# A change to a kernel

A Trainium2 kernel in raw Bass. Each change is traced through the code before it is run; then its result is given, and at the end why.

## The inputs

From the reference program:

~~~python
kernel_name = 'mk_recurrent_d2_jaxref_r8_0a98ec'
~~~

The reference program's inputs, by name, type and shape:

~~~text
L0_attn_x: float32 [4, 512, 256]
L0_attn_wq: float32 [256, 2048]
L0_attn_wk: float32 [256, 512]
L0_attn_wv: float32 [256, 64]
L0_attn_wo: float32 [256, 256]
L0_ffn_w_gate_up: float32 [2048, 256]
L0_ffn_w_proj: float32 [256, 1024]
L1_attn_Wq: float32 [256, 256]
L1_attn_bq: float32 [256]
L1_attn_Wk: float32 [256, 256]
L1_attn_bk: float32 [256]
L1_attn_Wv: float32 [256, 256]
L1_attn_bv: float32 [256]
L1_attn_Wo: float32 [256, 256]
L1_attn_bo: float32 [256]
L1_ffn_W0: float32 [1024, 256]
L1_ffn_bias0: float32 [1024]
L1_ffn_W1: float32 [256, 1024]
L1_ffn_bias1: float32 [256]
~~~

## The kernel

This version passes the check below. Parts that the changes do not touch are left out, as marked.

~~~python
import numpy as np
import concourse.bass as bass
from concourse import mybir
from contextlib import ExitStack
F32 = mybir.dt.float32
F32R = mybir.dt.float32r
BF16 = mybir.dt.bfloat16
F16 = mybir.dt.float16
ALU = mybir.AluOpType
ACT = mybir.ActivationFunctionType
AX = mybir.AxisListType
P = 128
B, SEQ, DIM = 4, 512, 256
TT = SEQ // P
DC = DIM // P
EPS = 1e-5
NH, NKV, DQK, DV = 16, 4, 128, 16
REP = NH // NKV
WIN, FRONT = 64, 32
SCALE0 = 1.0 / float(np.sqrt(np.float32(DQK)))
QT = 32
NT = P // QT
SPAN = WIN + QT
NWIN = (TT - 1) * NT
MASKED = -1e30
SLOT = 32
DVE1 = DV + 1
HID = 1024
HC = HID // P
GS = 64
EPS_RMS = float(np.finfo(np.float32).eps)
HD = 16
GH = 4
NG = NH // GH
# ... lines 35 to 48 stand in the diff
    def __init__(self, sem, per):
        self.sem, self.per = sem, per
    def at(self, b, count):
        return b * self.per + count
def misc_jobs(b):
    jobs = []
    for s in range(NKV * TT):
        jobs += [("rope", r) for r in rope_at(s)] + ffn_at(b, s) + ([("ot", 0)] if s == OT_UNIT else [])
        if b == 0 and s in TURN_UNITS:
            jobs += [("wt", 2 * TURN_UNITS.index(s) + k) for k in range(2)]
    jobs += [("proj", 0), ("proj", 1), ("ot", 1), ("wo0", 0), ("wo0", 1), ("proj", 2), ("proj", 3)]
    jobs += [("xh", 0), ("wo0", 2), ("wo0", 3), ("xh", 1), ("v1", 0)] + [("qk", j) for j in range(4)] + [("v1", 1)]
    jobs += [("dup", i) for i in range(HC)] + [("mt", 0)] + [("down", t) for t in range(TT)]
    jobs += [("mt", g) for g in range(1, NG)]
    return jobs
def misc_order():
    front = [("xt", 0, c) for c in range(DC)] + [("rope", r) for r in range(5)]
    order = [(0, name) for name in front + [("v0",)]]
    for b in range(B):
        following = [(b + 1, name) for name in front] if b + 1 < B else []
        order += [(b, name) for name in misc_jobs(b)] + following + [(b, ("wo1", t)) for t in range(TT)]
        order += [(b + 1, ("v0",))] if b + 1 < B else []
    return order
PLACED = {"xt": (2, 0), "xh": (3, 0), "qk": (1, 2, 3, 4), "v1": (5, 0), "dup": (2, 2, 2, 2, 3, 4, 2, 3), "down": (4, 1, 2, 3), "mt": (2, 2, 3, 2)}
LENT = {("rope", 1): 3, ("rope", 2): 4, ("wo1", 1): 3, ("wo1", 2): 4, ("wo1", 3): 5, ("proj", 2): 4, ("proj", 3): 5, ("wo0", 2): 0, ("wo0", 3): 6}
def misc_banks(order):
    bank, turn = {}, 0
    for b, name in order:
        if name[0] in PLACED:
            bank[b, name] = PLACED[name[0]][name[-1] % len(PLACED[name[0]])]
            if name == ("xt", 0, 0):
                turn = 1
        elif name in LENT:
            bank[b, name] = LENT[name]
        else:
            bank[b, name] = turn % 3
            turn += 1
    before, last = {}, {}
    for job in order:
        before[job] = last.get(bank[job])
        last[bank[job]] = job
    return bank, before
OT_UNIT = NKV * TT - 1
FFN_FIRST = [0, 0, 0, 2, 1, 1, 2, 2, 2, 1, 1, 1, 1, 2, 0, 0]
PREPARED = {1: 2, 3: 3, 6: 4, 8: 5}
TERN_FIRST = {0: 1, 3: 2, 5: 3, 8: 4, 10: 5}
TERN_SECOND = {1: 1, 4: 2, 6: 3, 9: 4, 11: 5}
SPLIT_AT = {13: ((0, 0),), 14: ((0, 1), (1, 0)), 15: ((1, 1),)}
TURN_UNITS = (2, 7, 12)
FFN_LATER = [0, 0, 2, 2, 0, 0, 2, 2, 0, 0, 2, 2, 2, 1, 1, 0]
def ffn_at(b, s):
    per_unit = FFN_LATER if b else FFN_FIRST
    n = sum(per_unit[:s])
    return [(("gate", "up")[k % 2], k // 2) for k in range(n, n + per_unit[s])]
def rope_at(s):
    g, t = s // TT, s % TT
    if g + 1 >= NKV:
        return []
    return [5 * (g + 1) + i for i in ((0, 1), (2, 3), (4,), ())[t]]
def build(nc, A, out):
    ctx = ExitStack()
    with ctx:
        def sb(name, shape, dt=F32):
            return ctx.enter_context(nc.sbuf_tensor(name, shape, dt))
        def sem(name):
            return ctx.enter_context(nc.semaphore(name))
        def sig(name, per):
            return Signal(sem(name), per)
        wrope = sb("wrope", [P, 5, DC, DQK])
        wv_sb = sb("wv_sb", [P, DC, NKV * DV])
        wo0_sb = sb("wo0_sb", [P, 2, DIM])
        wguT = sb("wguT", [P, DC, 2 * HID], F32R)
        wpT = sb("wpT", [P, HC, DIM])
        w1q_sb = sb("w1q_sb", [P, DC, DIM])
        w1k_sb = sb("w1k_sb", [P, DC, DIM])
        w1v_sb = sb("w1v_sb", [P, DC, DIM])
        wo1_sb = sb("wo1_sb", [P, 2, DIM])
        w0T = sb("w0T", [P, 3, DC, HID], BF16)
        w1T = sb("w1T", [P, 3, HC, DIM], BF16)
        bqk_sb = sb("bqk_sb", [P, 7])
        b0_sb = sb("b0_sb", [P, HC])
        bv_bc = sb("bv_bc", [P, DIM])
        bo_bc = sb("bo_bc", [P, DIM])
        b1_bc = sb("b1_bc", [P, DIM])
        cos_sb = sb("cos_sb", [P, SEQ])
        sin_sb = sb("sin_sb", [P, SEQ])
        mask_first = sb("mask_first", [P, NT, P])
        mask_rest = sb("mask_rest", [P, P])
        ident = sb("ident", [P, P])
        identb = sb("identb", [P, P], BF16)
        ones1 = sb("ones1", [P, 1])
        warm = sb("warm", [P, 1])
        X = sb("X", [P, 2, TT, DIM])
        xnT = sb("xnT", [P, DC, SEQ])
        xnT_hi = sb("xnT_hi", [P, DC, SEQ], F32R)
        xnT_lo = sb("xnT_lo", [P, DC, SEQ], F32R)
        stats = sb("stats", [P, TT, 6])
        meanvar = sb("meanvar", [P, TT, 2])
        rstd = sb("rstd", [P, TT])
        newton = sb("newton", [P, 3, TT])
        H = sb("H", [P, HC, SEQ])
        th = sb("th", [P, 2, SEQ])
        H16 = H[:, :, :].bitcast(F16)
        V0 = sb("V0", [P, TT, NKV * DVE1])
        VW = sb("VW", [P, NWIN, NKV * DVE1])
        V1 = sb("V1", [P, TT, NH, DVE1])
        o_turned = sb("o_turned", [P, SEQ])
# ... lines 156 to 160 left out
        mx1 = sb("mx1", [P, 2, 4 * GH])
        nm1 = sb("nm1", [P, 2, 4 * GH])
# ... lines 163 to 188 left out
        Tn = cut(4096, 2, HD, GH * (S16 // 2))
# ... lines 190 to 194 left out
        mr = cut(6656, 2, P)[0:4 * GH].bitcast(F32R)
# ... lines 196 to 221 left out
        bank = [ctx.enter_context(nc.psum_tensor(f"bank{i}", [P, 512], F32)) for i in range(8)]
        s_bank, t_bank, o_bank, m_bank = bank[0:2], bank[2:4], bank[4], bank[5:8]
        order = misc_order()
        at = {job: n for n, job in enumerate(order)}
        bank_of, before = misc_banks(order)
# ... lines 227 to 231 left out
        def scores_bank(m):
            return first_ring[m % 6] if m < FIRST else s_ring[(m - FIRST) % 3]
        def scores_column(m):
            i = m % (4 * GH)
            hp, t = (i % GH // 2, i // GH) if m < FIRST else (i // 8, i // 2 % 4)
# ... lines 237 to 239 left out
        def turned_bank(n):
            if n < WIDE_FROM:
                return t_ring[ring_slot(n) % 4]
            return last_ring[(n - WIDE_FROM) % 6]
        misc_full = sem("misc_full")
        L0S, L1S = NKV * TT, 4 * NH
        s_full = sig("s_full", L0S + L1S)
        L0T = NKV * TT
        t_full = sig("t_full", L0T + L1S)
# ... lines 249 to 301 left out
        mx1_done = sig("mx1_done", 4 * NH)
# ... lines 303 to 305 left out
        p1_ready = sig("p1_ready", 4 * NH)
# ... lines 307 to 316 left out
        def released(name):
            kind, n = name[0], name[-1]
            return {
                "xt": lambda: [(xlo_ready, n + 1)],
                "xh": lambda: [(xnT_ready, DC + n + 1)],
# ... lines 322 to 329 left out
                "qk": lambda: [(lo_ready, n + 1)] + ([((qf_ready, kf_ready)[n], 1)] if n < 2 else []),
                "v1": lambda: [(v1_ready, n + 1)],
                "dup": lambda: [(gelu_done, n + 1)],
                "mt": lambda: [(mrlo_ready, n + 1)],
                "down": lambda: [(e_ready, n + 1)],
# ... lines 335 to 357 left out
        def deal(eng, b, g, pars):
            half = g // 2
            eng.wait_ge(spilled[half].sem, spilled[half].at(b, N_SPILL * 16))
            for par in pars:
                for dup in range(2):
                    rows = slice(par * HALF + dup * 2 * HD, par * HALF + (dup + 1) * 2 * HD)
                    for dst, which in ((Qp, 0), (Kp, 1 + dup)):
# ... lines 365 to 373 left out
        def _(sp):
# ... lines 375 to 448 left out
            for b in range(B):
# ... lines 450 to 473 left out
                for g in range(1, NG):
                    if g >= 2:
                        sp.wait_ge(t_full.sem, t_full.at(b, L0T + 4 * GH * (g - 1)))
# ... lines 477 to 553 left out
        def _(act):
# ... lines 555 to 596 left out
            def xnT_half(b, h):
                misc_wait(act, b, ("xh", h))
                src = misc(b, ("xh", h))[:, :].rearrange("p (c n) -> p c n", c=DC)
                nc.scalar.activation(xnT[:, :, h * 256:(h + 1) * 256], src, ACT.Copy).then_inc(xnT_ready.sem, 1)
            def xnT_copies(b):
                for c in range(DC):
                    name = ("xt", 0, c)
# ... lines 604 to 606 left out
                for c in range(DC):
                    nc.scalar.activation(xnT_hi[:, c, :], misc(b, ("xt", 0, c))[:, :], ACT.Copy)\
# ... lines 609 to 643 left out
            def high_part(b, j):
                misc_wait(act, b, ("qk", j))
                src = misc(b, ("qk", j))[:, :]
# ... lines 647 to 652 left out
            def first_queries(b):
                src = misc(b, ("qk", 0))[:, :].rearrange("p (q s) -> p q s", s=S16)
# ... lines 655 to 662 left out
            for b in range(B):
# ... lines 664 to 703 left out
                for i in range(HC):
                    if i == DEAL_GELU:
                        deal(act, b, 1, range(1, 2))
                    misc_wait(act, b, ("dup", i))
                    nc.scalar.activation(H16[:, i, 0:SEQ], misc(b, ("dup", i))[:, :], ACT.Gelu,
                                         bias=b0_sb[:, i:i + 1]).then_inc(gelu_done.sem, 1)
                def max_high(g):
                    misc_wait(act, b, ("mt", g))
                    nc.scalar.activation(mr[:, 0, :], misc(b, ("mt", g))[0:4 * GH, 0:P], ACT.Copy)\
# ... lines 713 to 725 left out
                for g in range(NG):
                    for i in range(4 * GH):
                        n = 4 * GH * g + i
                        act.wait_ge(t_full.sem, t_full.at(b, L0T + n + 1))
                        nc.scalar.activation(P1[:, n % 8, :], turned_bank(n)[:, :], ACT.Exp, scale=SCALE1)\
                            .then_inc(p1_ready.sem, 1)
# ... lines 732 to 736 left out
        def _(pe):
# ... lines 738 to 750 left out
            def turn_rows(b):
                for c in range(DC):
                    name = ("xt", 0, c)
# ... lines 754 to 760 left out
            def turn_half(b, h):
                name = ("xh", h)
# ... lines 763 to 788 left out
            def scores0(b, u):
# ... lines 790 to 796 left out
                elif b:
                    pe.wait_ge(mx1_done.sem, mx1_done.at(b, 0))
                    pe.wait_ge(p1_ready.sem, p1_ready.at(b, 0))
# ... lines 800 to 805 left out
            def turn_probs0(b, u):
# ... lines 807 to 809 left out
                elif b:
                    pe.wait_ge(p1_ready.sem, p1_ready.at(b, 0))
# ... lines 812 to 853 left out
            for b in range(B):
# ... lines 855 to 919 left out
                def qk_half(j, h):
                    w = (w1q_sb, w1k_sb)[j % 2]
                    if h == 0:
                        misc_take(pe, b, ("qk", j))
                    cols = slice(h * 256, (h + 1) * 256)
                    for c in range(DC):
                        mm = nc.tensor.matmul(misc(b, ("qk", j))[:, cols], w[:, c, (j // 2) * P:(j // 2 + 1) * P],
                                              xnT[:, c, cols], start=(c == 0), stop=(c == DC - 1))
                    if h == 1:
                        misc_done(mm, ("qk", j))
                def values1(j, t):
                    if t == 0:
                        misc_take(pe, b, ("v1", j))
                    tok = (2 * j + t) * P
                    for c in range(DC):
                        mm = nc.tensor.matmul(misc(b, ("v1", j))[:, t * DIM:(t + 1) * DIM],
                                              xnT[:, c, tok:tok + P], w1v_sb[:, c, :],
                                              start=(c == 0), stop=(c == DC - 1))
                    if t == 1:
                        misc_done(mm, ("v1", j))
                pe.wait_ge(xnT_ready.sem, xnT_ready.at(b, DC + 1))
                for j in range(4):
                    qk_half(j, 0)
                values1(0, 0)
                turn_half(b, 1)
                values1(0, 1)
                pe.wait_ge(xnT_ready.sem, xnT_ready.at(b, DC + 2))
                for j in range(4):
                    qk_half(j, 1)
                values1(1, 0)
                values1(1, 1)
                if b == 0:
                    pe.wait_ge(f_part, 4)
                    pe.wait_ge(f_part_act, 4)
                def up1_job(i):
                    name = ("dup", i)
                    misc_take(pe, b, name)
                    if i == 0:
                        pe.wait_ge(x16_ready.sem, x16_ready.at(b, DC))
                    elif i == 4:
                        pe.wait_ge(mx1_done.sem, mx1_done.at(b, 11))
                    elif i == 5:
                        pe.wait_ge(mx1_done.sem, mx1_done.at(b, 12))
                    for n, (k, c) in enumerate((k, c) for k in range(3) for c in range(DC)):
                        mm = nc.tensor.matmul(misc(b, name)[:, :], w0T[:, k, c, i * P:(i + 1) * P],
                                              x16[:, c, :], start=(n == 0), stop=(n == 3 * DC - 1))
                    misc_done(mm, name)
                def scores_first(m):
                    h, t = m % GH, m // GH
                    if m >= 6:
                        pe.wait_ge(mx1_done.sem, mx1_done.at(b, m - 5))
                    elif m >= 4:
                        pe.wait_ge(lo_ready.sem, lo_ready.at(b, m - 1))
                    elif m == 3:
                        pe.wait_ge(v1_ready.sem, v1_ready.at(b, 2))
                    elif m == 2:
                        pe.wait_ge(lo_ready.sem, lo_ready.at(b, 1))
                    elif m == 0:
                        pe.wait_ge(v1_ready.sem, v1_ready.at(b, 1))
                    if m == 0:
                        pe.wait_ge(qf_ready.sem, qf_ready.at(b, 1))
                        pe.wait_ge(kf_ready.sem, kf_ready.at(b, 1))
                    rows = slice(h * ROWS, (h + 1) * ROWS)
                    nc.tensor.matmul(scores_bank(m)[:, :], Q_first[rows, t * P:(t + 1) * P], K_first[rows, :],
                                     start=True, stop=True).then_inc(s_full.sem, 1)
                def scores1(m):
                    g, i = m // (4 * GH), m % (4 * GH)
                    hp, t, par = i // 8, i // 2 % 4, i % 2
                    pe.wait_ge(mx1_done.sem, mx1_done.at(b, m - 2 if m >= FIRST + 2 else m - 3))
                    rows = slice(par * HALF, (par + 1) * HALF)
                    nc.tensor.matmul(scores_bank(m)[:, :], Qp[rows, 2 * g + hp, t * P:(t + 1) * P],
                                     Kp[rows, 2 * g + hp, :], start=True, stop=True)\
                        .then_inc(s_full.sem, 1)
                def scores_ahead(m):
                    if m % (4 * GH) == 0:
                        g = m // (4 * GH)
                        pe.wait_ge(dealt[g].sem, dealt[g].at(b, N_DEAL * 16))
                    scores1(m)
                    scores1(m + 1)
                def turn_max(g):
# ... lines 1000 to 1006 stand in the diff
                    keys = slice(k * P, (k + 1) * P)
                    for par in range(2):
                        n = 4 * GH * g + GH * k + 2 * hp + par
                        slot = ring_slot(n) - 4
                        if n >= WIDE_FROM + 6:
                            pe.wait_ge(p1_ready.sem, p1_ready.at(b, n - 5))
                        elif n >= WIDE_FROM:
                            k3, in_t = divmod(n - WIDE_FROM, 2)
                            if in_t:
                                pe.wait_ge(p1_ready.sem, p1_ready.at(b, WIDE_FROM - 2 + k3))
                            else:
                                pe.wait_ge(mx1_done.sem, mx1_done.at(b, 4 * NH - 2 + k3))
                        elif slot < 0:
                            pe.wait_ge(e_ready.sem, e_ready.at(b, n + 1))
                        elif slot == MT_SLOTS[0]:
                            pe.wait_ge(mrlo_ready.sem, mrlo_ready.at(b, 2))
                        elif slot == MT_SLOTS[1] + 1:
                            pe.wait_ge(mrlo_ready.sem, mrlo_ready.at(b, 3))
                        else:
                            earlier = slot - (slot > MT_SLOTS[0]) - (slot > MT_SLOTS[1] + 1)
                            pe.wait_ge(p1_ready.sem, p1_ready.at(b, earlier + 1))
                        rows = slice(par * HALF, (par + 1) * HALF)
                        nc.tensor.matmul(turned_bank(n)[:, :], Kp[rows, 2 * g + hp, keys], Qp[rows, 2 * g + hp, :],
                                         start=True, stop=False)
                    for par in range(2):
                        n = 4 * GH * g + GH * k + 2 * hp + par
                        rows = slice(par * HALF, (par + 1) * HALF)
                        nc.tensor.matmul(turned_bank(n)[:, :], mones[rows, :], mrow[g % 2][rows, hp, :],
                                         start=False, stop=True).then_inc(t_full.sem, 1)
                def attend1(g, k):
                    pe.wait_ge(p1_ready.sem, p1_ready.at(b, 4 * GH * g + GH * (k + 1)))
                    if k == 0:
                        pe.wait_ge(o_step.sem, o_step.at(b, 3 * (NKV + g - 1) + 1))
                    for h in range(GH):
                        n = 4 * GH * g + GH * k + h
                        mm = nc.tensor.matmul(o_bank[h * SLOT:h * SLOT + DVE1, :], V1[:, k, GH * g + h, :],
                                              P1[:, n % 8, :], start=(k == 0), stop=(k == TT - 1))
                    if k == TT - 1:
                        mm.then_inc(o_full.sem, 1)
                def down(t):
                    name = ("down", t)
                    misc_take(pe, b, name)
                    if t == 1:
                        pe.wait_ge(mx1_done.sem, mx1_done.at(b, FIRST))
                    for n in range(3 * HC):
                        i, part = n // 3, n % 3
                        if t == 0 and part == 0:
                            pe.wait_ge(gelu_done.sem, gelu_done.at(b, i + 1))
                        mm = nc.tensor.matmul(misc(b, name)[:, 0:DIM], H16[:, i, t * P:(t + 1) * P],
                                              w1T[:, part, i, :], start=(n == 0), stop=(n == 3 * HC - 1))
                    misc_done(mm, name)
                for t in range(TT):
                    for h in range(GH):
                        scores_first(GH * t + h)
                    up1_job(t)
                up1_job(4)
                up1_job(5)
                scores_ahead(FIRST)
                up1_job(6)
                scores_ahead(FIRST + 2)
                up1_job(7)
                turn_max(0)
                if b == 0:
                    pe.wait_ge(f_part_pool, 4)
# ... lines 1071 to 1077 stand in the diff
                    for k in range(TT):
                        for hp in range(2):
                            n = 4 * GH * g + GH * k + 2 * hp
                            scores_turned(g, k, hp)
                            if n + LEAD < 4 * NH:
                                scores_ahead(n + LEAD)
                            if (k, hp) == (1, 0) and g + 1 < NG:
                                turn_max(g + 1)
                        if k or g:
                            attend1(g if k else g - 1, (k - 1) % TT)
                if b + 1 < B:
                    turn_rows(b + 1)
                attend1(NG - 1, TT - 1)
                if b + 1 < B:
                    front(b + 1)
                pe.wait_ge(y_ready.sem, y_ready.at(b, 2))
                for t in range(TT):
                    rows = slice(t * P, (t + 1) * P)
                    token_rows(b, ("wo1", t), lambda c: Y[:, c, rows], lambda c: wo1_sb[:, c, :], 2)
                if b + 1 < B:
                    values0(b + 1)
        @block.vector
        def _(dve):
            nc.vector.memset(mones[:, :].bitcast(F32), 0.0).then_inc(const_set, 1)
            dve.wait_ge(const_set, 1)
            for par in range(2):
                nc.vector.memset(mones[par * HALF:par * HALF + 2, :].bitcast(F32), 1.0).then_inc(const_set, 1)
            nc.vector.memset(ones1[:, :], 1.0).then_inc(const_set, 1)
            nc.vector.memset(V0[:, :, :].rearrange("p t (g d) -> p t g d", d=DVE1)[:, :, :, DV:DVE1], 1.0)\
                .then_inc(const_set, 1)
            nc.vector.memset(V1[:, :, :, HD:DVE1], 1.0).then_inc(const_set, 1)
            nc.vector.memset(o_bank[:, :], 0.0).then_inc(const_set, 1)
            def scales(n):
                i = TERN_ORDER[n]
                dve.wait_ge(tern_act, 3 * n + 3)
                nc.vector.tensor_reduce(tsum[i], grouped(tern_a[n % 2]), AX.X, ALU.add).then_inc(tern_scaled, 1)
                dve.wait_ge(tern_scaled, 3 * n + 1)
                nc.vector.tensor_scalar(tscl[i], tsum[i], 1.0 / GS, 1e-8, ALU.mult, ALU.max).then_inc(tern_scaled, 1)
                dve.wait_ge(tern_scaled, 3 * n + 2)
                nc.vector.tensor_scalar(tthr[i], tscl[i], 257.0 / 512.0, None, ALU.mult).then_inc(tern_scaled, 1)
                dve.wait_ge(tern_scaled, 3 * n + 3)
            def quantise(n, k):
                i, w, a, s = TERN_ORDER[n], tern_w[n % 2], tern_a[n % 2], tern_s[n % 2]
                if k:
                    dve.wait_ge(tern_step, 4 * n + k)
                if k == 0:
                    op = nc.vector.tensor_tensor(grouped(a), grouped(a), spread(tthr[i]), ALU.is_gt)
                elif k == 1:
                    op = nc.vector.tensor_tensor(a, a, s, ALU.mult)
                elif k == 2:
                    op = nc.vector.tensor_tensor(grouped(a), grouped(a), spread(tscl[i]), ALU.mult)
                elif k == 3:
                    op = nc.vector.tensor_tensor(a, a, w, ALU.subtract)
                else:
                    op = nc.vector.tensor_tensor(tern_q[:, i * PIECE:(i + 1) * PIECE], w, a, ALU.add)
                op.then_inc(tern_ready if k == 4 else tern_step, 1)
            def split_ffn1(n, k):
                parts = ffn1_parts(n)
                dve.wait_ge(f_part_act, 2 * n + k + 1)
                if k == 1:
                    dve.wait_ge(f_part, 2 * n + 1)
                nc.vector.tensor_tensor((fraw[n], parts[:, 2, :])[k], fraw[n], parts[:, k, :], ALU.subtract)\
                    .then_inc(f_part, 1)
            def rsqrt(src, scale, eps, signal, b, base, tiles=slice(0, TT)):
                v, h, a = (newton[:, n, tiles] for n in range(3))
                y, ints = rstd[:, tiles], lambda ap: ap.bitcast(mybir.dt.int32)
                chain = [
                    lambda: nc.vector.tensor_scalar(v, src, scale, eps, ALU.mult, ALU.add),
                    lambda: nc.vector.tensor_scalar(h, v, -0.5, None, ALU.mult),
                    lambda: nc.vector.tensor_scalar(ints(y), ints(v), 1, None, ALU.arith_shift_right),
                    lambda: nc.vector.tensor_scalar(ints(y), ints(y), -1.0, float(0x5F3759DF), ALU.mult, ALU.add),
                ] + 3 * [
                    lambda: nc.vector.tensor_tensor(a, y, y, ALU.mult),
                    lambda: nc.vector.tensor_tensor(a, a, h, ALU.mult),
                    lambda: nc.vector.scalar_tensor_tensor(out=y, in0=a, scalar=1.5, in1=y,
                                                           op0=ALU.add, op1=ALU.mult),
                ]
                assert len(chain) == RSQRT
                for n, link in enumerate(chain):
                    link().then_inc(signal.sem, 1)
# ... lines 1158 to 1181 left out
            def low_rows(b):
                for c in range(DC):
                    misc_wait(dve, b, ("xt", 0, c))
                    dve.wait_ge(xhi_ready.sem, xhi_ready.at(b, c + 1))
                    nc.vector.tensor_tensor(xnT_lo[:, c, :], misc(b, ("xt", 0, c))[:, :], xnT_hi[:, c, :],
# ... lines 1187 to 1238 left out
            def outputs1(b, g):
                v = turn_outputs(b, NKV + g)[:, :, 0:HD].rearrange("p (k s) d -> p k s d", k=2)
                dst = Tn[:, :, :, g * 8:(g + 1) * 8].rearrange("p k d s -> p k s d")
                r = rden[:, :].rearrange("p (k s) -> p k s", k=2).unsqueeze(3)\
                    .broadcast_to([P, 2, S16 // 2, HD])
                nc.vector.tensor_tensor(dst, v, r, ALU.mult).then_inc(o_step.sem, 1)
# ... lines 1245 to 1268 left out
            for b in range(B):
# ... lines 1270 to 1296 left out
                    if t == 0:
                        rsqrt(src[:, DIM:DIM + TT], 1.0 / HID, 4 * EPS_RMS, fr_step, b, 0)
                    nc.vector.tensor_scalar(F[:, t, :], src[:, 0:DIM], rstd[:, t:t + 1], None, ALU.mult)\
                        .then_inc(f_ready.sem, 1)
                def gated_attention(t):
                    misc_wait(dve, b, ("wo0", t))
                    dve.wait_ge(g_ready.sem, g_ready.at(b, t + 1))
                    nc.vector.tensor_tensor(F[:, t, :], misc(b, ("wo0", t))[:, 0:DIM], TE0[:, t, :], ALU.mult)\
                        .then_inc(sg_step.sem, 1)
                    add_residual(b, t, t + 1, x1_ready)
                for h in range(2):
                    pair = (2 * h, 2 * h + 1)
                    for t in pair:
                        gated_ffn(t)
                    for t in pair:
                        gate_of(b, 0, t, F[:, t, :])
                    for t in pair:
                        gated_attention(t)
                    base = 2 * TT + RSQRT + h * (TT + RSQRT)
                    for t in pair:
                        row_stats(b, 1, t)
                    dve.wait_ge(ln_step.sem, ln_step.at(b, base + 2))
                    norm(b, 1, pair, base)
                def half_rows(h):
                    cols = slice(h * 256, (h + 1) * 256)
                    dve.wait_ge(xnT_ready.sem, xnT_ready.at(b, DC + h + 1))
                    nc.vector.tensor_copy(x16[:, :, cols], xnT[:, :, cols]).then_inc(x16_ready.sem, 1)
                def values1(j):
                    misc_wait(dve, b, ("v1", j))
                    src = misc(b, ("v1", j))[:, :].rearrange("p (t h d) -> p t h d", t=2, d=HD)
                    bias = bv_bc[:, :].rearrange("p (h d) -> p h d", d=HD).unsqueeze(1)\
                        .broadcast_to([P, 2, NH, HD])
                    nc.vector.tensor_tensor(V1[:, 2 * j:2 * j + 2, :, 0:HD], src, bias, ALU.add)\
                        .then_inc(v1_ready.sem, 1)
                def low_part(j):
                    misc_wait(dve, b, ("qk", j))
                    dve.wait_ge(hi_ready.sem, hi_ready.at(b, j + 1))
                    src, (hi, lo) = misc(b, ("qk", j))[:, :], (stage[j // 2][:, j % 2, part, :] for part in range(2))
                    if j % 2 == 0:
                        src = src.rearrange("p (q s) -> p q s", s=S16)
                        hi = hi.rearrange("p (s q) -> p q s", s=S16)
                        lo = lo.rearrange("p (s q) -> p q s", s=S16)
                    nc.vector.scalar_tensor_tensor(out=lo, in0=src, scalar=bqk_sb[:, j:j + 1], in1=hi,
                                                   op0=ALU.add, op1=ALU.subtract)\
                        .then_inc(lo_ready.sem, 1)
                half_rows(0)
                values1(0)
                half_rows(1)
                def first_keys():
                    nc.vector.tensor_scalar(K_first, misc(b, ("qk", 1))[:, :], bqk_sb[:, 4:5], bqk_sb[:, 6:7],
                                            ALU.mult, ALU.add).then_inc(kf_ready.sem, 1)
                misc_wait(dve, b, ("qk", 1))
                first_keys()
                dve.wait_ge(qf_ready.sem, qf_ready.at(b, 1))
                low_part(0)
                low_part(1)
                values1(1)
                low_part(2)
                low_part(3)
                def maximum(m):
                    g, i = m // (4 * GH), m % (4 * GH)
                    column = scores_column(m)
                    dve.wait_ge(s_full.sem, s_full.at(b, L0S + m + 1))
                    nc.vector.tensor_reduce(mx1[:, g % 2, column:column + 1], scores_bank(m)[:, :], AX.X, ALU.max)\
                        .then_inc(mx1_done.sem, 1)
                def negate_max(g):
                    dve.wait_ge(mx1_done.sem, mx1_done.at(b, 4 * GH * (g + 1)))
                    nc.vector.tensor_scalar(nm1[:, g % 2, :], mx1[:, g % 2, :], -1.0, None, ALU.mult)\
                        .then_inc(nm1_ready.sem, 1)
                def max_low(g):
                    misc_wait(dve, b, ("mt", g))
                    dve.wait_ge(mrhi_ready.sem, mrhi_ready.at(b, g + 1))
                    nc.vector.tensor_tensor(mr[:, 1, :], misc(b, ("mt", g))[0:4 * GH, 0:P], mr[:, 0, :],
                                            ALU.subtract).then_inc(mrlo_ready.sem, 1)
                def ffn_rows(t):
                    misc_wait(dve, b, ("down", t))
                    nc.vector.tensor_tensor(e16[:, t, 0:DIM], misc(b, ("down", t))[:, 0:DIM], b1_bc[:, :],
                                            ALU.add).then_inc(e_ready.sem, 1)
                for m in range(4 * NH):
                    maximum(m)
# ... lines 1377 to 1391 stand in the diff
                outputs1(b, NG - 2)
                outputs1(b, NG - 1)
                dve.wait_ge(o_step.sem, o_step.at(b, 3 * (NKV + NG)))
                for k in range(2):
                    nc.vector.transpose(Y[:, k, :], Tn[:, k, :, :].rearrange("p d c -> p (d c)"))\
                        .then_inc(y_ready.sem, 1)
                dve.wait_ge(g_ready.sem, g_ready.at(b, 2 * TT))
                def gated_output(t):
                    misc_wait(dve, b, ("wo1", t))
                    dve.wait_ge(biased.sem, biased.at(b, t + 1))
                    nc.vector.scalar_tensor_tensor(out=F[:, t, :], in0=misc(b, ("wo1", t))[:, 0:DIM], scalar=0.5,
                                                   in1=TE1[:, t, :], op0=ALU.mult, op1=ALU.mult)\
                        .then_inc(sg_step.sem, 1)
                if b + 1 < B:
                    low_rows(b + 1)
                    for r in range(5):
                        times_cos(b + 1, r)
                        if r:
                            times_sin(b + 1, r - 1)
                    gated_output(0)
                    times_sin(b + 1, 4)
                else:
                    gated_output(0)
                for t in range(1, TT):
                    gated_output(t)
                if b + 1 < B:
                    values0(b + 1)
def constants():
    inv = 1.0 / 10000.0 ** (np.arange(0, DQK, 2)[:DQK // 2].astype(np.float32) / DQK)
    ang = np.outer(np.arange(SEQ, dtype=np.float32), inv)
    c, s = np.cos(ang).astype(np.float32).T, np.sin(ang).astype(np.float32).T
    i, j = np.arange(P)[:, None], np.arange(P)[None, :]
    first = ((j <= i) & (j > i - WIN)) | ((j < FRONT) & (j <= i - WIN))
    first = np.tile(first.reshape(NT, 1, QT, P), (1, REP, 1, 1)).reshape(NT, P, P).transpose(1, 0, 2)
    q, w = np.tile(np.arange(QT), REP)[:, None], np.arange(SPAN)[None, :]
    rest = np.concatenate([(w <= q + WIN) & (w > q), np.ones((P, FRONT), bool)], axis=1)
    return {
        "cos": np.concatenate([c, c]), "sin": np.concatenate([-s, s]),
        "mask_first": np.where(first, 0.0, MASKED).astype(np.float32),
        "mask_rest": np.where(rest, 0.0, MASKED).astype(np.float32),
        "ident": np.eye(P, dtype=np.float32),
    }
def kernel(L0_attn_x, L0_attn_wq, L0_attn_wk, L0_attn_wv, L0_attn_wo, L0_ffn_w_gate_up, L0_ffn_w_proj,
           L1_attn_Wq, L1_attn_bq, L1_attn_Wk, L1_attn_bk, L1_attn_Wv, L1_attn_bv, L1_attn_Wo, L1_attn_bo,
           L1_ffn_W0, L1_ffn_bias0, L1_ffn_W1, L1_ffn_bias1):
    import concourse.bacc as bacc
    import ml_dtypes
    from concourse.bass_utils import run_bass_kernel_spmd
    def halves(w):
        return np.asarray(w).reshape(DIM, -1, DQK // 2, 2).transpose(1, 0, 3, 2).reshape(-1, DIM, DQK)
    rope_weights = np.concatenate([halves(L0_attn_wk)[:, None],
                                   halves(L0_attn_wq).reshape(NKV, REP, DIM, DQK)], axis=1)
    rope_weights = rope_weights.reshape(5 * NKV, DIM, DQK)
    wo1 = np.asarray(L1_attn_Wo).reshape(2, S16 // 2, NG, GH, DIM).transpose(0, 3, 2, 1, 4)
    def dealt(v):
        v = np.asarray(v)
        return np.swapaxes(v.reshape(*v.shape[:-1], 2, 2, GH, HD), -3, -2).reshape(v.shape)
    bq, bk = (dealt(v).reshape(2, P) for v in (L1_attn_bq, L1_attn_bk))
    own = np.arange(P) // HD % 2 == 0
    data = {
        "x": L0_attn_x, "wrope": rope_weights, "wv": L0_attn_wv,
        "wo0": L0_attn_wo, "wgu": L0_ffn_w_gate_up, "wp": L0_ffn_w_proj,
        "w1q": dealt(L1_attn_Wq), "w1k": dealt(L1_attn_Wk), "w1v": L1_attn_Wv, "wo1": wo1.reshape(DIM, DIM),
        "w0T": np.asarray(L1_ffn_W0).T, "w1T": np.asarray(L1_ffn_W1).T,
        "bqk": np.stack([bq[0], bk[0], bq[1], bk[1], own, np.where(own, bq[0], 0), np.where(own, bk[0], 0)],
                        axis=1).astype(np.float32),
        "b0": np.asarray(L1_ffn_bias0).reshape(HC, P).T,
        "bv": L1_attn_bv, "bo": L1_attn_bo, "b1": L1_ffn_bias1,
        "identb": np.eye(P, dtype=ml_dtypes.bfloat16), **constants(),
    }
    nc = bacc.Bacc("TRN2", target_bir_lowering=False, num_devices=1)
    arrays, A = {}, {}
    for name, a in data.items():
        a = np.ascontiguousarray(a)
        arrays["in_" + name] = a
        A[name] = nc.dram_tensor("in_" + name, a.shape, mybir.dt.from_np(a.dtype), kind="ExternalInput").ap()
    out = nc.dram_tensor("out", (B, SEQ, DIM), F32, kind="ExternalOutput").ap()
    build(nc, A, out)
    result = run_bass_kernel_spmd(nc, [arrays], core_ids=[0])
    return result.results[0]["out"]
~~~

## The check

Each version is built for the chip and then run in the instruction-level simulator with its race detector on. The run must end, and the outputs must be finite and agree with the reference within bounds. A version can fail by a data race, a semaphore race, a deadlock, NaN or inf, wrong values, a read of memory that it has not written, or a refusal by the build. The simulator fills memory that was never written with NaN and refuses most reads of bytes that still belong to an earlier tile.

## Change 1, to the kernel above

~~~diff
--- before.py
+++ after.py
@@ -35,14 +35,14 @@
 SCALE1 = 1.0 / float(np.sqrt(HD))
 HALF = 4 * HD
 NPAIR = NH // 2
-LEAD = 4 * GH + 12
+LEAD = 4 * GH + 20
 WIDE_FROM = 4 * NH - LEAD
 N_SPILL, N_DEAL = 4, 8
 FIRST = 4 * GH
 MT_SLOTS = (6, 6 + 4 * GH)
 ROWS = 2 * HD
 DEAL_GELU = 2
-FFN_ROWS, GATES = (19, 21, 23, 25), (24, 26, 29, 33)
+FFN_ROWS, GATES = (19, 23, 27, 31), (22, 26, 30, 34)
 RSQRT = 13
 S16 = SEQ // 32
 class Signal:
@@ -1000,7 +1000,7 @@
                     pe.wait_ge(nm1_ready.sem, nm1_ready.at(b, g + 1))
                     misc_take(pe, b, ("mt", g))
                     if g:
-                        pe.wait_ge(p1_ready.sem, p1_ready.at(b, (3, 19, 33)[g - 1]))
+                        pe.wait_ge(p1_ready.sem, p1_ready.at(b, (3, 19, WIDE_FROM - 3)[g - 1]))
                     misc_done(nc.tensor.transpose(misc(b, ("mt", g))[0:4 * GH, 0:P], nm1[:, g % 2, :],
                                                   ident[:, :]), ("mt", g))
                 def scores_turned(g, k, hp):
@@ -1071,7 +1071,8 @@
                     pe.wait_ge(f_part_act, 2 * N_F)
                 for t in range(TT):
                     down(t)
-                    scores_ahead(FIRST + 4 + 2 * t)
+                    scores_ahead(FIRST + 4 + 4 * t)
+                    scores_ahead(FIRST + 6 + 4 * t)
                 pe.wait_ge(dealt[0].sem, dealt[0].at(b, N_DEAL * 16))
                 for g in range(NG):
                     pe.wait_ge(m_loaded[g % 2].sem, m_loaded[g % 2].at(b, 64 * (g // 2) + 64))
@@ -1377,15 +1378,16 @@
                     g, i = m // (4 * GH), m % (4 * GH)
                     if i == 15:
                         negate_max(g)
-                    if i == 15 and g >= 2:
-                        outputs1(b, g - 2)
-                    if m == FIRST + 5 or i == 2 and g >= 2:
+                    if m == 4 * NH - 9:
+                        outputs1(b, 0)
+                    if m == FIRST + 5 or i == 10 and g >= 2:
                         max_low(g - 1)
                     if m in FFN_ROWS:
                         ffn_rows(FFN_ROWS.index(m))
                     if m in GATES:
                         t = GATES.index(m)
                         gate_of(b, 1, t, e16[:, t, 0:DIM])
+                outputs1(b, 1)
                 max_low(NG - 1)
                 if b + 1 < B:
                     first_norm(b + 1)
~~~

### Trace

1. The diff, in order.
- `LEAD` goes from 28 to 36, so `WIDE_FROM` goes from 36 to 28. This moves `turned_bank`, the waits in `scores_turned`, and `scores_ahead(n + LEAD)`.
- `FFN_ROWS` becomes (19, 23, 27, 31) and `GATES` (22, 26, 30, 34): places in the Vector queue.
- In `turn_max`, the literal 33 becomes `WIDE_FROM - 3` = 25, a wait on `p1_ready` before "mt" 3.
- After each `down(t)` there are now two `scores_ahead` calls.
- On the Vector engine, `outputs1(b, 0)` moves from m=47 to m=55. `max_low(1)` and `max_low(2)` move from m=34, 50 to m=42, 58. `outputs1(b, 1)` goes just after the loop.

2. Is every score issued once and in order? `scores_ahead(FIRST)` and `FIRST + 2` give 16 to 19. The down loop gives 20..23, 24..27, 28..31 and 32..35. The main loop starts at n=0 with 36 and ends at n=26 with 62, 63. All 64 are covered, in the order in which `maximum(m)` counts `s_full`.

3. Bank reuse by the scores. `scores1(m)` for m>=18 waits for `mx1_done` m-2, which means maximum m-3 is finished, and `s_ring` has three banks. For m=35 it waits for 33, so score 32 has been read. This closes.

4. Does m=32, now in the down loop, block on `dealt[2]`? It waits for `N_DEAL * 16`. Where group 2 is dealt is left out. In the passing code score 32 came at n=4, before turned score 9, and "mt" 1 was reduced only at m=34. So that deal cannot have depended on mt 1 or anything later. Of the main-loop work moved behind score 32, only turned scores 0..5 lie between the two positions. The printed `t_full` wait for g=2 asks for 16 turned scores, more than the passing code had by then, so the deal is not behind that either.

5. Down products against the Vector queue. `ffn_rows(0)` after m=19 needs `down(0)`, which comes before score 20. `ffn_rows(1)` after m=23 needs `down(1)`, issued after scores 20..23. Likewise 27 with `down(2)` and 31 with `down(3)`. `down(2)` takes misc bank 2 from "mt" 0, released by `max_low(0)` at m=21, already issued. The gates at 22, 26, 30, 34 each follow their `ffn_rows`, and score 34 precedes the main loop. No cycle appears.

6. Narrow ring. The first four turned scores wait on `e_ready` 1..4, all reachable by m=31. `ring_slot` is left out, but the waits imply one slot for mt 1 after n=5 and one for mt 2 after n=21. Turned score 9 then has `slot` 6 and waits for `mrlo_ready` 2, from `max_low(1)` at m=42. Scores 42, 43 were issued at n=6, before 9. Turned score 25 has `slot` 23 and waits for `mrlo_ready` 3, from m=58, issued at n=22. Both are ahead of their waiter.

7. Moved outputs. `outputs1(b, 0)` after m=55 needs `attend1(0, 3)`, which the tensor queue reaches after n=18, having issued scores 54, 55. Score 55 needs only `mx1_done` 53. Then `attend1(1, 0)` waits for the first output step, which the Vector queue can take before m=56. Scores 56..59 come before that attend; 59 waits for 57, which lies behind `outputs1(b, 0)`, whose attend is already issued. `outputs1(b, 1)` needs `attend1(1, 3)` after n=34, and turned score 32 needs `mx1_done` 64, complete before it. No deadlock.

8. Wide ring entry. Even places n=28, 30, 32 wait for `mx1_done` 62, 63, 64: scores 61, 62, 63, at `s_ring` indices 0, 1, 2 as before. Odd places 29, 31, 33 wait for `p1_ready` 26, 27, 28: turned 25, 26, 27, in ring slots 27, 28, 29, modulo four 3, 0, 1. The old 33, 34, 35 had slots 35, 36, 37, again 3, 0, 1. A shift of 8 keeps the phase modulo four. From n=34 on, the wait n-5 frees place n-6.

9. Is mt 3 safe? Turned 24 has slot 26, modulo four 2; old turned 32 had slot 34, also 2. `p1_ready` 25 means exponential 24 is done, and the wide ring leaves that bank out. `negate_max(3)` comes at m=63 before `turn_max(3)` after n=37. The replaced wait follows exactly.

10. End of the batch. 8 is not a multiple of six, so the last occupants rotate: index 4 held 58 at the end, now 62. `turn_rows(b + 1)` precedes `attend1(NG - 1, TT - 1)` and writes "xt" 1 into misc bank 0. The waits of `scores_first` and `scores1` suggest bank 0 is `s_ring` index 2, hence `last_ring` index 4. Does it wait for `p1_ready` 63 rather than 59? The body of `turn_rows` is left out. Printed waits `p1_ready.at(b, 0)` in `scores0` and `turn_probs0` cover the whole previous batch. The later front work follows `attend1`, which waits for 64. This place remains open, with no printed line against it.

11. Double buffers. `negate_max(2)` at m=47 overwrites `nm1` half 0 after `turn_max(0)`. `negate_max(3)` at m=63 overwrites half 1; score 63 is issued at n=26, after `turn_max(1)`. The Trainium skill states that matmuls complete in program order, so `s_full` covers both. `P1[:, n % 8, :]` keeps its order, since turned and attend positions do not move.

12. Weighing. No new instruction kind or shape appears, and the moved places shift consistently by eight scores. The riskiest printed access is turned 28..33 in the wide ring's banks, closed by `mx1_done` 62..64 and `p1_ready` 26..28. The residual risk is a PSUM race at `turn_rows` if its unprinted wait was fitted to the old rotation. The forecast is a pass, with moderate confidence.

Verdict before the run: it passes the check (chance of passing: 57 in 100).

### Result

The version failed with a data race.

~~~text
PsumBankConflict: PSUM bank conflict (core 0): Activation READ(bank5) and the earlier PE WRITE(bank5) both use PSUM bank 5, partitions 0-31, and nothing orders them: the earlier instruction is PE instruction #852 and engine Activation is only synchronized with PE instructions through #839.
Prior Instruction I-4354 :  PE Matmult out=[dt.float32@bank5_set+384:[[512, 128], [1, 128]]] in=[dt.float32@ident_set:[[128, 128], [1, 128]], dt.float32@region_set+10624:[[12800, 128], [1, 128]]] start_tensor_calc=True stop_tensor_calc=True is_transpose=True tile_size=(128, 128) tile_position=(0, 0)  update:S[misc_full]++1
Current Instruction I-1735 : ACT Activation wait:S[t_full]>=79 out=[dt.float32@region_set+3072:[[12800, 128], [1, 512]]] in=[dt.float32@bank5_set:[[512, 128], [1, 512]], 0, 0.25, 0] func=ActivationFunctionType.Exp  update:S[p1_ready]++1
~~~

## Trying a fix

Step 10 raised this hazard and left it open. PE #852, writing bank5+384, is likely `turn_rows`' "xt" transpose; the Exp waiting for `t_full` 79 = 16 + 63 reads turned 62. With `WIDE_FROM` 28, (62 - 28) % 6 = 4, so that write needs `p1_ready` 63; likely 59 remains.

~~~diff
--- before.py
+++ after.py
@@ -1088,4 +1088,5 @@
                             attend1(g if k else g - 1, (k - 1) % TT)
                 if b + 1 < B:
+                    pe.wait_ge(p1_ready.sem, p1_ready.at(b, 4 * NH - 1))
                     turn_rows(b + 1)
                 attend1(NG - 1, TT - 1)
~~~

Count 63 covers exponentials 0 to 62, the last reader of bank5, before any next-batch transpose. Turned 62 is already issued, as are the attends that free its `P1` place, so the wait should not deadlock. Turned 63 has index 5, another bank, and later front work follows the wait for 64. The remaining risk is a left-out wait of a later batch that was also fitted to the old lead. Chance of passing: 86 in 100.

The patched version passed the check.

The run confirms that ordering the exponential of turned 62 before `turn_rows` clears the conflict; it was not run on a chip. The patch cures the fault and keeps the change. It orders a little more than the reported conflict needs: "xt" 0, in misc bank 2, now also waits for count 63, though only "xt" 1 goes to bank 0. That 59 remains inside `turn_rows` was a guess at left-out lines; `attend1(3, 2)` has already waited for 60, so such a wait would order nothing more. The instruction numbers support naming `turn_rows`. If PE #839 is the closing matmul of turned 62, then #840 closes turned 63, #841 to #844 are `attend1(3, 2)`, and four transposes for each "xt" end at #852. No other printed place needs mending.

## Why change 1 failed

The deciding rule is in the Trainium skill's page "PSUM — Partial Sum Buffer": two engines on one bank and quadrant at once raise `PSUM_COLLISION`, and readers mostly get wrong data. Even without a collision in time, a transpose that lands first overwrites turned 62 before its exponential has read it. On a chip the values could therefore be wrong; this was not run. Before the change that bank's last reader was the exponential of turned 58, covered by `attend1(3, 2)`. `misc_banks` follows only misc jobs and orders nothing against turned scores.

The trace in hindsight. Step 10 reached the exact place and asked the right question. It then left it open, "with no printed line against it", and step 12 forecast a pass. The statements offered there are true but do not reach `turn_rows`: the `p1_ready.at(b, 0)` waits in `scores0` and `turn_probs0` guard those functions' own later writes, and `attend1`'s wait for 64 follows the transposes.

One more printed fact would have sharpened it. The last printed wait on `p1_ready` before `turn_rows` is that of `attend1(3, 2)`, for 16·3 + 12 = 60. That is enough for 58 and not for 62, so a forecast of a pass had to rest on a left-out wait. The patched version supplies the missing one in print.

Step 12's claim that "the moved places shift consistently by eight scores" is also too broad. `FFN_ROWS` and `GATES` move by other amounts, and a shift of eight keeps the phase of the four-bank ring but not of the six-bank one.

The arithmetic of steps 8 and 10 holds.

To carry over. When a change shifts the start of a PSUM ring by an amount that is not a multiple of its length, recompute which item ends in each bank, and compare it with the last wait the next writer of that bank has passed.
